# A change to a kernel

A Trainium2 kernel in raw Bass. Each change is traced through the code before it is run; then its result is given, and at the end why.

## The inputs

From the reference program:

~~~python
kernel_name = 'mk_prb_d2_jaxref_r8_2739e7'
~~~

The reference program's inputs, by name, type and shape:

~~~text
L0_attn_hidden_states: float32 [4, 512, 256]
L0_attn_w_qkv: float32 [768, 256]
L0_attn_b_qkv: float32 [768]
L0_attn_w_out: float32 [256, 256]
L0_attn_b_out: float32 [256]
L0_ffn_gate_weight: float32 [16, 256]
L0_ffn_w_gate: float32 [16, 256, 176]
L0_ffn_w_up: float32 [16, 256, 176]
L0_ffn_w_down: float32 [16, 176, 256]
L0_ffn_ws_gate: float32 [256, 352]
L0_ffn_ws_up: float32 [256, 352]
L0_ffn_ws_down: float32 [352, 256]
L1_attn_w_qkv: float32 [384, 256]
L1_attn_b_qkv: float32 [384]
L1_attn_w_out: float32 [256, 256]
L1_attn_b_out: float32 [256]
L1_ffn_W1: float32 [7, 256, 256]
L1_ffn_Wg: float32 [7, 256, 256]
L1_ffn_W2: float32 [7, 256, 256]
L1_ffn_Ws1: float32 [256, 256]
L1_ffn_Wsg: float32 [256, 256]
L1_ffn_Ws2: float32 [256, 256]
L1_ffn_gate_w: float32 [256, 7]
L1_ffn_gate_b: float32 [7]
L1_ffn_biases: float32 [7]
~~~

## The kernel

This version passes the check below. Parts that the changes do not touch are left out, as marked.

~~~python
import concourse.bass as bass
from concourse import mybir
from contextlib import ExitStack
P = 128
B, S, H = 4, 512, 256
T = B * S
TT = T // P
KH = H // P
QT = S // P
E0, TOP0, F0, FS0 = 16, 4, 176, 352
E1, TOP1, F1 = 7, 3, 256
NE, TOP, F = (E0, E1), (TOP0, TOP1), (F0, F1)
# ... lines 13 to 16 left out
WD = 2 * KH * P + H
# ... lines 18 to 20 left out
WE1 = KH * 2 * WD
NCH1 = (E1 + 1) * KH
NFS0, NFS1 = 3, F1 // P
NG, R, HD = 8, 4, 8
# ... lines 25 to 39 stand in the diff
    with ctx:
        i32, u32 = mybir.dt.int32, mybir.dt.uint32
        def place(name, col, shape, dt=f32):
            return nc.alloc_sbuf_tensor_at(name, shape, dt, offset=SBUF0 + 4 * col)
        def sem(name):
            return ctx.enter_context(nc.semaphore(name))
        SM, M = 4096, 6688
        x = place("x", 0, [P, TT, H])
        const = place("const", SM, [P, CF])
        bias = place("bias", SM + 832, [P, BF])
        st = place("st", SM + 1368, [P, TT, 6])
        mv = place("mv", SM + 1464, [P, TT, 2])
        zero = place("zero", SM + 1496, [P, 2])
# ... lines 53 to 55 left out
        slot = [place(f"slot{l}", SM + 2144 + 64 * l, [P, TT * TOP[l]], i32) for l in range(2)]
# ... lines 57 to 61 left out
        xt0, xn0, aw0, work0 = M + 2960, M + 11152, M + 15280, M + 19440
        stg0, buf0 = M + 34816, M + 38464
        xn1, xt1, aw1, on1 = M + 20528, M + 24656, M + 34912, M + 40576
        rt1 = on1 + 2048
# ... lines 66 to 73 stand in the diff
            e, k = NE[l], TOP[l]
            shapes = {"r8": [TT, 8], "m8": [TT, 8], "i8": [TT, 8], "fi": [TT, k], "oh": [TT, k, e], "mask": [TT, e],
                      "tmp": [TT, k, e], "scan0": [25, e], "scan1": [25, e], "base": [TT, e], "cmpb": [2 * NPAIR[l] * e]}
            return {n: place(f"{n}_{l}", cols[n], [P] + s, u32 if n == "i8" else f32) for n, s in shapes.items()}
# ... lines 78 to 96 left out
        hb = [place(f"hb{l}", a + 3592, [P, 2, F1]) for l, (a, c) in enumerate(two)]
        hbh = [place(f"hbh{l}", c, [P, 2, 2 * KH, P], f32r) for l, (a, c) in enumerate(two)]
        hbl = [place(f"hbl{l}", c + 1024, [P, 2, 2 * KH, P], f32r) for l, (a, c) in enumerate(two)]
        yb = [place(f"yb{l}", c + 2048, [P, 2, 2, H]) for l, (a, c) in enumerate(two)]
        yg = [place(f"yg{l}", M, [P, B, TOP[l], QT, H]) for l in range(2)]
        shared = (work0 + 4608, M + 12288)
        hs_hi = [place(f"hs_hi{l}", c, [P, 4, S], f32r) for l, c in enumerate(shared)]
        hs_lo = [place(f"hs_lo{l}", c + 2048, [P, 4, S], f32r) for l, c in enumerate(shared)]
        sgs = [place(f"sgs{l}", c + 4096, [P, 2, S]) for l, c in enumerate(shared)]
# ... lines 106 to 114 stand in the diff
        fills = const[:, CF0 + 2 * P + 96:CF0 + 2 * P + 96 + NJ]
        token = const[:, CF - 5 - TT:CF - 5]
        choice = const[:, CF - 5:CF - 1]
        upper = const[:, CF - 1:CF]
        bq0, bq1 = bias[:, 0:6], bias[:, 6:9]
        gate_b, route_b = bias[:, 9:9 + E1], bias[:, 9 + E1:9 + 2 * E1]
        bo = [bias[:, BF - (2 - i) * H:BF - (1 - i) * H] for i in range(2)]
        def carve(tensor):
            at = [0]
            def take(*shape):
                n = 1
                for s in shape:
                    n *= s
                ap = tensor[:, at[0]:at[0] + n]
                at[0] += n
                if len(shape) == 2:
                    ap = ap.rearrange("p (a b) -> p a b", b=shape[1])
                if len(shape) == 3:
                    ap = ap.rearrange("p (a b c) -> p a b c", b=shape[1], c=shape[2])
                return ap
            return take
        def attention_weights(l, aw, nq, ng):
            take = carve(awr[l])
            a = [take(aw), take(aw)]
            q0, o0 = KH * ng, KH * ng + KH * nq
            return [(w[:, q0:o0].rearrange("p (k n) -> p k n", k=KH),
# ... lines 141 to 149 stand in the diff
        v_hi, v_lo = tr(QT, H), tr(QT, H)
        p_hi, p_lo = tr(QT, S), tr(QT, S)
        c_hi, c_lo = tr(KH, S), tr(KH, S)
        vt = tf(KH, S)
        prob = tf(QT, S)
        sm = tf(4, QT)
        work_r1, work_f1 = place("work_r1", M, [P, 13824], f32r), place("work_f1", M + 13824, [P, 6704])
        tr, tf = carve(work_r1), carve(work_f1)
        qc_hi, qc_lo = tr(KH, S), tr(KH, S)
        kc_hi, kc_lo = tr(S), tr(S)
        qs = [tr(S) for _ in range(2)]
        qm = [tr(S) for _ in range(2)]
        km = [tr(R, S) for _ in range(4)]
        mz = tr(QT, R, 32)
        kv = tf(S)
        va = tf(QT, NG, 32)
        pt = [tf(R, S) for _ in range(2)]
# ... lines 167 to 173 stand in the diff
        s_raw, s_split, s_wh = sem("s_raw"), sem("s_split"), sem("s_wh")
        s_dve, s_xb, s_ve, s_rt = sem("s_dve"), sem("s_xb"), sem("s_ve"), sem("s_rt")
        s_xn, s_xnT, s_xh, s_xl = sem("s_xn"), sem("s_xnT"), sem("s_xh"), sem("s_xl")
        s_lg, s_ex, s_exd, s_lc = sem("s_lg"), sem("s_ex"), sem("s_exd"), sem("s_lc")
        a_pj, a_hi, a_lo, a_vt, a_vx = sem("a_pj"), sem("a_hi"), sem("a_lo"), sem("a_vt"), sem("a_vx")
        a_vh, a_vl, a_sc, a_m, a_n = sem("a_vh"), sem("a_vl"), sem("a_sc"), sem("a_m"), sem("a_n")
        a_e, a_r, a_p, a_pt, a_ph, a_pl = (sem(n) for n in ("a_e", "a_r", "a_p", "a_pt", "a_ph", "a_pl"))
        a_cx, a_ch, a_cl, a_o, a_y = (sem(n) for n in ("a_cx", "a_ch", "a_cl", "a_o", "a_y"))
        f_gu, f_s, f_h, f_hi, f_lo, f_dn, f_y = (sem(n) for n in ("f_gu", "f_s", "f_h", "f_hi", "f_lo", "f_dn", "f_y"))
        s_out = sem("s_out")
        m_mask, m_pre, m_tot, m_slot = (sem(n) for n in ("m_mask", "m_pre", "m_tot", "m_slot"))
        m_init, m_dc, m_scat = sem("m_init"), sem("m_dc"), sem("m_scat")
        m_ws, m_wsh, m_wsl = sem("m_ws"), sem("m_wsh"), sem("m_wsl")
        w_raw, w_hi, w_pool = [sem(f"w_raw{i}") for i in range(3)], sem("w_hi"), sem("w_pool")
        m_raw, m_whi, m_wlo, m_ps = [sem(f"m_raw{i}") for i in range(4)], sem("m_whi"), sem("m_wlo"), sem("m_ps")
        m_xb, m_st = ([sem(f"{n}{i}") for i in range(2)] for n in ("m_xb", "m_st"))
        m_ix, m_tx, m_xh, m_xl = (sem(n) for n in ("m_ix", "m_tx", "m_xh", "m_xl"))
        m_u, m_sg, m_h, m_pad = sem("m_u"), sem("m_sg"), sem("m_h"), sem("m_pad")
        m_th, m_hh, m_hl, m_d, m_y = (sem(n) for n in ("m_th", "m_hh", "m_hl", "m_d", "m_y"))
        m_yg, m_fin = [sem(f"m_yg{b}") for b in range(B)], sem("m_fin")
# ... lines 194 to 203 left out
        def scattered(l, n):
            return n + l * 16 * TT * TOP0
        def choices(l, n):
            return 2 * (n + l * TOP0)
# ... lines 208 to 214 stand in the diff
        b_nh, b_nl, b_o, b_y = (sem(n) for n in ("b_nh", "b_nl", "b_o", "b_y"))
        xg = [nc.dram_tensor(f"xg{l}", (ROWS[l], HX), f32, kind="Internal").ap() for l in range(2)]
        yk = [nc.dram_tensor(f"yk{l}", (TOP[l] * T + PAD, H), f32, kind="Internal").ap() for l in range(2)]
        block = ctx.enter_context(nc.Block())
        SPLIT_A0, SPLIT_A1 = 1, 3
        def expert0(e):
            return wexp[0][:, e * WE0:(e + 1) * WE0]
        def xt_bank(layer, b, k):
            return 2 * k + b if layer == 1 and b < 2 else 2 * b + k
# ... lines 224 to 236 stand in the diff
                sp.dma_start(x[:, b * QT:(b + 1) * QT, :],
                             x_in[b * S:(b + 1) * S, :].rearrange("(p t) h -> p t h", t=QT)).then_inc(s_x[b], 16)
            sp.dma_start(const[:], const_in).then_inc(s_c, 16)
            sp.dma_start(bias[:], bias_in).then_inc(s_c, 16)
            sp.dma_start(raw0[:], aw0_in).then_inc(s_raw, 16)
            sp.dma_start(ws_raw[:], ws0_in.rearrange("(f p) c -> p f c", p=P)).then_inc(m_ws, 16)
            sp.wait_ge(s_split, SPLIT_A0)
            for l in range(2):
                n = ROWS[l] // PAD
                sp.dma_start(xg[l].rearrange("(n p) h -> n p h", p=PAD),
                             pad_in[l * PAD:(l + 1) * PAD, :].unsqueeze(0).broadcast_to([n, PAD, HX])).then_inc(m_init, 16)
            def load_expert(e):
                if e >= 3:
                    sp.wait_ge(w_pool, e - 2)
                sp.dma_start(stage0[:, e % 3, :], moe0_in[e * P:(e + 1) * P, :]).then_inc(w_raw[e % 3], 16)
            def load_pair(l, j):
                if j >= 2:
                    sp.wait_ge(m_tx, pairs(l, j - 1))
                    sp.wait_ge(m_ix, pairs(l, j - 1))
                sp.dma_start(xb[l][:, j % 2], xg[l][j * 2 * P:(j + 1) * 2 * P, :].rearrange("(n p) h -> p n h", p=P)
                             ).then_inc(m_xb[j % 2], 16)
            def load_results(l, b, k):
                r = k * T + b * S
                sp.dma_start(yg[l][:, b, k], yk[l][r:r + S, :].rearrange("(p t) h -> p t h", t=QT)).then_inc(m_yg[b], 16)
            for e in range(4):
                load_expert(e)
            sp.wait_ge(m_scat, scattered(0, 16 * TT * TOP0))
# ... lines 264 to 268 left out
            for j in range(2, NPAIR[0]):
# ... lines 270 to 272 left out
                if j == 12:
                    sp.wait_ge(w_pool, E0)
                    sp.dma_start(raw1[0][:], aw1_in[:, 0:AWA]).then_inc(s_raw, 16)
                    sp.dma_start(raw1[1][:], aw1_in[:, AWA:AW1]).then_inc(s_raw, 16)
            for i in range(2):
                sp.wait_ge(m_st[i], pairs_by_two(0, 32, NPAIR[0] // 2))
# ... lines 279 to 290 stand in the diff
            for n in range(4):
                load_weights(n)
            sp.wait_ge(m_scat, scattered(1, 16 * TT * TOP1))
            sp.wait_ge(b_nt, 2 * B)
# ... lines 295 to 303 left out
            for i in range(2):
                sp.wait_ge(m_st[i], pairs_by_two(1, 32, len(range(i, NPAIR[1], 2))))
# ... lines 306 to 308 left out
            for b in range(B):
                sp.wait_ge(f_y, batches(1, b + 1))
                sp.wait_ge(m_fin, b + 1)
                sp.dma_start(out[b * S:(b + 1) * S, :].rearrange("(p t) h -> p t h", t=QT),
                             x[:, b * QT:(b + 1) * QT, :]).then_inc(s_out, 16)
            sp.wait_ge(s_out, 16 * B)
        @block.gpsimd
        def _(pool):
            nc.gpsimd.memset(zero[:, 0:1], 0.0).then_inc(s_zero, 1)
            nc.gpsimd.memset(zero[:, 1:2], -0.5).then_inc(s_zero, 1)
# ... lines 319 to 321 left out
            def root(layer, b):
                pool.wait_ge(s_ve, layer * B + b + 1)
                nc.gpsimd.tensor_tensor(rs[:, 2, b * QT:(b + 1) * QT], rs[:, 0, b * QT:(b + 1) * QT],
                                        zero[:, 1:2].broadcast_to([P, QT]), ALU.pow).then_inc(s_rt, 1)
            for b in range(B):
                root(0, b)
            def add_bias(layer):
                pool.wait_ge(s_xn, (layer + 1) * TT)
                nc.gpsimd.tensor_tensor(x[:], x[:], bo[layer].unsqueeze(1).broadcast_to([P, TT, H]),
                                        ALU.add).then_inc(s_xb, 1)
            def dispatch(l, n):
# ... lines 333 to 337 left out
                if t == 0:
# ... lines 339 to 342 left out
                    nc.gpsimd.tensor_tensor(column(0), token, choice[:, k:k + 1].broadcast_to([P, TT]), ALU.add).then_inc(m_dc, 1)
                    high(column(1), wk[l][:].rearrange("p (t k) -> p t k", k=TOP[l])[:, :, k]).then_inc(m_dc, 1)
                    pool.wait_ge(m_dc, choices(l, k + 1))
                at = t * TOP[l] + k
# ... lines 347 to 361 left out
            def add_results(l, b):
                pool.wait_ge(m_yg[b], 16 * (TOP[l] + l * TOP0))
                for k in (0, 2) if l == 0 else (1,):
                    nc.gpsimd.tensor_tensor(yg[l][:, b, k], yg[l][:, b, k], yg[l][:, b, k + 1], ALU.add).then_inc(m_ps, 1)
# ... lines 366 to 377 left out
            for j in range(NPAIR[0]):
# ... lines 379 to 381 left out
                if j == 16:
                    for i, c in enumerate((slice(0, AWA), slice(AWA, AW1))):
                        pool.wait_ge(s_wh, 2 + i)
                        nc.gpsimd.tensor_tensor(awr[1][:, AW1 + c.start:AW1 + c.stop], raw1[i][:],
                                                awr[1][:, c].bitcast(f32), ALU.subtract).then_inc(s_split, 1)
            for b in range(B):
                add_results(0, b)
# ... lines 389 to 400 stand in the diff
                    return w[:, 0:WD], w[:, WD:2 * WD]
# ... lines 402 to 408 stand in the diff
                    if 0 <= u < TT:
                        for i in range(TOP1):
                            dispatch(1, u * TOP1 + i)
# ... lines 412 to 422 left out
        def _(pe):
# ... lines 424 to 427 left out
            def tokens_t(layer, b):
                pe.wait_ge(s_xn, layer * TT + (b + 1) * QT)
                for k in range(KH):
                    for t in range(QT):
                        ins = nc.tensor.transpose(psum[:, xt_bank(layer, b, k), t * P:(t + 1) * P],
                                                  xn[layer][:, b * QT + t, k * P:(k + 1) * P], ident)
                    ins.then_inc(s_xnT, 1)
            def logits(layer, b, o):
                gate_hi, gate_lo = (w0_hi[2], w0_lo[2]) if layer == 0 else (w1_hi[2], w1_lo[2])
                tok = slice(b * S, (b + 1) * S)
                for k in range(KH):
                    ins = mm3(o, gate_hi[k], gate_lo[k], xt_hi[layer][:, k, tok], xt_lo[layer][:, k, tok], k == 0, k == KH - 1)
                ins.then_inc(s_lg, 1)
# ... lines 441 to 485 left out
            def pair_up(l, j, off):
# ... lines 487 to 490 left out
                for i in range(2):
                    o = psum[:, 2 * (j % 2) + i, 0:width]
                    for c in range(KH):
                        at = (c * width, WR0 + c * width) if l == 0 else (2 * c * WD, (2 * c + 1) * WD)
# ... lines 495 to 609 left out
            pe.wait_ge(s_split, SPLIT_A0)
# ... lines 611 to 640 left out
            tokens_t(1, 0)
            NP, NQ = NG * QT * R, NG * QT
            def project(n, b1, o):
                for i in range(KH):
                    ins = mm3(o, w1_hi[0][:, i, n * P:(n + 1) * P], w1_lo[0][:, i, n * P:(n + 1) * P],
                              xt_hi[1][:, i, bass.ts(b1, S)], xt_lo[1][:, i, bass.ts(b1, S)], i == 0, i == KH - 1)
                ins.then_inc(b_pj, 1)
            def values_by_key(o):
# ... lines 649 to 662 stand in the diff
                t, r = i // R, i % R
                nc.tensor.matmul(psum[:, 1 + i % 2, :], qs[g % 2][:, t * P:(t + 1) * P],
                                 km[g % 4][:, r, :], start=True, stop=True).then_inc(b_sn, 1)
            def scores_t(b, g, i):
# ... lines 667 to 672 left out
                ins.then_inc(b_st, 1)
            def values(b, g, t):
# ... lines 675 to 691 left out
                    ins = nc.tensor.transpose(psum[:, 0, t * P:(t + 1) * P],
                                              mz[:, t].rearrange("p r c -> p (r c)").bitcast(f32), ident)
                ins.then_inc(b_mt, 1)
# ... lines 695 to 707 stand in the diff
                        values(b, s - 2, QT - 2 + i // 2)
# ... lines 709 to 719 stand in the diff
                        pe.wait_ge(b_qm, b * NG + s)
                    if back:
                        if i in TRANSPOSED:
# ... lines 723 to 753 stand in the diff
                        pe.wait_ge(s_xl, 2 * B + (6 if n < 2 else 8))
                        logits(1, n, psum[:, 4 + n, :])
                if not front:
                    values(b, s - 1, QT - 2)
                    values(b, s - 1, QT - 1)
            def sequence(b, last):
                for s in range(2, NG + (1 if last else 2)):
                    stage(b, s, last)
                if last:
                    pe.wait_ge(b_on, b * NG + NG)
                    outputs_t(b, NG - 1)
            tokens_t(1, 1)
            tokens_t(1, 2)
            pe.wait_ge(s_split, SPLIT_A1)
            pe.wait_ge(s_xl, 2 * B + 2)
            project(2, 0, psum[:, 0, :])
# ... lines 770 to 785 stand in the diff
            stage(0, 1, False)
            sequence(0, False)
            with pe.Fori(1, B - 1) as b:
                sequence(b, False)
            sequence(B - 1, True)
            pe.wait_ge(b_on, B * NG + 1)
# ... lines 792 to 817 left out
        def _(act):
            def copy(o, i):
                return nc.scalar.copy(o, i)
            def high_parts(layer, b):
                for k in range(KH):
                    act.wait_ge(s_xnT, layer * 2 * B + b * KH + k + 1)
                    copy(xt_hi[layer][:, k, b * S:(b + 1) * S], psum[:, xt_bank(layer, b, k), :]).then_inc(s_xh, 1)
            def normalised(layer, b):
                act.wait_ge(s_nm, layer * B + b + 1)
                for t in range(b * QT, (b + 1) * QT):
                    nc.scalar.activation(xn[layer][:, t, 0:H], x[:, t, :], ACT.Identity, scale=rs[:, 4, t:t + 1],
                                         bias=rs[:, 7, t:t + 1]).then_inc(s_xn, 1)
            def logits(layer, b, o):
                act.wait_ge(s_lg, layer * B + b + 1)
                copy(lt[layer][:, b, :], o).then_inc(s_lt, 1)
# ... lines 833 to 835 left out
            def shared(l, nf):
                for j in range(B * nf):
# ... lines 838 to 840 left out
                    copy(hs_hi[l][:, j % 4, :], hhs[l][:, j % 2, :]).then_inc(f_hi, 1)
            def high_expert(e):
# ... lines 843 to 845 left out
                nc.scalar.activation(w[:, WR0 - H:WR0], r[:, WR0 - H:WR0], ACT.Identity, scale=upper).then_inc(w_hi, 1)
            def pair_high(l, j):
# ... lines 848 to 850 left out
                copy(xbh[l][:, j % 2].rearrange("p c t -> p (c t)"), psum[:, 4, :]).then_inc(m_xh, 1)
# ... lines 852 to 857 left out
            def hidden_high(l, j):
# ... lines 859 to 861 left out
                copy(hbh[l][:, j % 2].rearrange("p c t -> p (c t)"), psum[:, 5, :]).then_inc(m_hh, 1)
# ... lines 863 to 883 left out
            for b in range(B):
# ... lines 885 to 887 left out
                if b == 2:
                    act.wait_ge(s_raw, 16)
                    copy(awr[0][:, 0:AW0], raw0[:]).then_inc(s_wh, 1)
            def projections(b1, o0):
                for n in range(4):
                    act.wait_ge(a_pj, b1 * 6 + (n + 1))
                    nc.scalar.activation(qk_hi[:, n, :], psum[:, o0 + n, :], ACT.Identity, bias=bq0[:, n:n + 1]).then_inc(a_hi, 1)
            def values_projected(b1, o0):
                for n in (4, 5):
                    act.wait_ge(a_pj, b1 * 6 + (n + 1))
                    nc.scalar.activation(vt[:, n - 4, :], psum[:, o0 + n - 4, :], ACT.Identity, bias=bq0[:, n:n + 1]).then_inc(a_vt, 1)
            def values_by_key0(b1):
                for c in range(2):
                    act.wait_ge(a_vx, b1 * 2 + (c + 1))
                    copy(v_hi[:, 2 * c:2 * c + 2, :], psum[:, 6 + c, :].rearrange("p (t h) -> p t h", h=H)).then_inc(a_vh, 1)
            def attention0(b, last):
# ... lines 904 to 909 left out
                for t in range(QT):
                    act.wait_ge(a_pt, b * QT + (t + 1))
                    copy(p_hi[:, :, t * P:(t + 1) * P], psum[:, 4 + t, :].rearrange("p (c q) -> p c q", q=P)).then_inc(a_ph, 1)
                if not last:
                    values_projected(b + 1, 2)
                for c in range(KH):
                    act.wait_ge(a_cx, b * 2 + (c + 1))
                    copy(c_hi[:, c, :], psum[:, c, :]).then_inc(a_ch, 1)
# ... lines 918 to 921 left out
            for f in range(NFS0):
                copy(w_shared[0][f][:, 0, :], ws_raw[:, f, :]).then_inc(m_wsh, 1)
# ... lines 924 to 947 left out
            def more_experts(j):
                for e in {0: (9, 10), 1: (11,), 2: (12, 13), 3: (14,), 4: (15,)}.get(j, ()):
                    high_expert(e)
                if j == 18:
                    act.wait_ge(s_raw, 3 * 16)
                    for i, c in enumerate((slice(0, AWA), slice(AWA, AW1))):
                        copy(awr[1][:, c], raw1[i][:]).then_inc(s_wh, 1)
            routed(0, more_experts)
            for i in range(2):
                act.wait_ge(m_st[i], pairs_by_two(0, 32, NPAIR[0] // 2))
            for b in range(B):
# ... lines 959 to 987 stand in the diff
                    if isinstance(b, int) and (b, s, t) == (0, 2, 1):
                        gating_exp(E1, 2, TT)
                    if back:
                        g = s - 1
                        for h in range(2):
                            act.wait_ge(b_st, b * (2 * NG * QT) + ((g * QT + t) * 2 + h + 1))
                            if g * QT + t >= 2:
# ... lines 995 to 1019 stand in the diff
            normalised(1, B - 2)
            high_parts(1, 1)
            compact(2, 0, psum[:, 0, :], 0)
# ... lines 1023 to 1037 stand in the diff
                stage(0, s, False)
            with act.Fori(1, B - 1) as b:
                for s in range(2, NG + 2):
                    stage(b, s, False)
            for s in range(2, NG + 1):
                stage(B - 1, s, True)
            def weights_high(n):
# ... lines 1045 to 1051 left out
                copy(o, stage1[:, n % 4, :]).then_inc(m_whi, 1)
            act.wait_ge(m_scat, scattered(1, 16 * TT * TOP1))
            for n in range(2 * B):
                act.wait_ge(b_nt, n + 1)
                b, k = n // KH, n % KH
                copy(on_hi[:, k, b * S:(b + 1) * S], psum[:, n, :]).then_inc(b_nh, 1)
# ... lines 1058 to 1066 left out
        def _(dve):
# ... lines 1068 to 1073 left out
            def moments(layer, b):
# ... lines 1075 to 1081 left out
                v.tensor_scalar(rs[:, 0, tiles], mv[:, tiles, 1], EPS, None, ALU.add).then_inc(s_ve, 1)
            def root(layer, b):
# ... lines 1084 to 1090 left out
                v.scalar_tensor_tensor(out=rs[:, 7, tiles], in0=mv[:, tiles, 0], scalar=-1.0, in1=rstd,
                                       op0=ALU.mult, op1=ALU.mult).then_inc(s_nm, 1)
# ... lines 1093 to 1098 left out
            def take_logits(layer, ne):
                dve.wait_ge(s_lx, layer + 1)
                logits = psum[:, 4:8, :].rearrange("p b (t e) -> p (b t) e", e=P)[:, :, 0:ne]
                if layer == 0:
                    v.tensor_copy(lg[:, :, 0:ne], logits).then_inc(s_lc, 1)
                else:
                    v.tensor_tensor(lg[:, :, 0:ne], logits, gate_b.unsqueeze(1).broadcast_to([P, TT, ne]),
                                    ALU.add).then_inc(s_lc, 1)
# ... lines 1107 to 1168 left out
            def slot_steps(l):
# ... lines 1170 to 1228 left out
                at = q["cmpb"][0:1, :].rearrange("p (b e) -> p b e", e=e)
# ... lines 1230 to 1298 left out
            def projections(b1, o0):
                for n in range(4):
                    dve.wait_ge(a_hi, b1 * 4 + (n + 1))
                    v.scalar_tensor_tensor(out=qk_lo[:, n, :], in0=psum[:, o0 + n, :], scalar=bq0[:, n:n + 1],
                                           in1=qk_hi[:, n, :].bitcast(f32), op0=ALU.add, op1=ALU.subtract).then_inc(a_lo, 1)
# ... lines 1304 to 1311 left out
            dve.wait_ge(s_wh, 1)
            v.tensor_tensor(awr[0][:, AW0:2 * AW0], raw0[:], awr[0][:, 0:AW0].bitcast(f32),
                            ALU.subtract).then_inc(s_split, 1)
# ... lines 1315 to 1335 left out
            def values_by_key0(b1):
                for c in range(2):
                    dve.wait_ge(a_vh, b1 * 2 + (c + 1))
                    v.tensor_tensor(v_lo[:, 2 * c:2 * c + 2, :], psum[:, 6 + c, :].rearrange("p (t h) -> p t h", h=H),
                                    v_hi[:, 2 * c:2 * c + 2, :].bitcast(f32), ALU.subtract).then_inc(a_vl, 1)
            def attention0(b, last):
                for t in range(QT):
# ... lines 1343 to 1345 left out
                    v.tensor_scalar(sm[:, 1, t:t + 1], sm[:, 0, t:t + 1], -1.0 / 16.0, None, ALU.mult).then_inc(a_n, 1)
                for t in range(QT):
# ... lines 1348 to 1350 left out
                    v.tensor_scalar(prob[:, t, :], prob[:, t, :], sm[:, 3, t:t + 1], None, ALU.mult).then_inc(a_p, 1)
# ... lines 1352 to 1381 left out
                    low_parts(1, b - 2)
            root(1, B - 1)
            def clear():
                then(v.memset(va[:], 0.0))
# ... lines 1386 to 1393 stand in the diff
                else:
                    v.tensor_tensor(kc_lo[:], kv[:], kc_hi[:].bitcast(f32), ALU.subtract).then_inc(b_lo, 1)
            def values_by_key(b1, o):
                dve.wait_ge(b_vt, b1 + 1)
                v.tensor_copy(va[:, :, :, 0:HD], o.rearrange("p (t c) -> p t c", c=P)[:, :, 64:128]
                              .rearrange("p t (g d) -> p t g d", d=HD)).then_inc(b_va, 1)
            def normalise(b, g):
                dve.wait_ge(b_ox, b * NG + (g + 1))
                o = psum[:, 0, :].rearrange("p (q c) -> p q c", c=32)
                v.reciprocal(rec[:].unsqueeze(2), o[:, :, HD:HD + 1]).then_inc(b_rc, 1)
                dve.wait_ge(b_rc, b * NG + (g + 1))
                v.tensor_tensor(on[:, bass.ts(b, QT), g * 32:(g + 1) * 32].rearrange("p t (r d) -> p t r d", d=HD),
                                o[:, :, 0:HD].rearrange("p (t r) d -> p t r d", r=R),
                                rec[:].rearrange("p (t r) -> p t r", r=R).unsqueeze(3).broadcast_to([P, QT, R, HD]),
                                ALU.mult).then_inc(b_on, 1)
            def stage(b, s, last):
                front, following = not (last and s == NG), not last and s >= 1
                turn = turns(s, following)
                first = isinstance(b, int) and b == 0
                for i in range(QT * R):
# ... lines 1414 to 1419 left out
                    if i == turn["maxima"] + 1 and s >= 1:
                        dve.wait_ge(b_mt, b * NG + s)
                        v.tensor_tensor(qm[(s - 1) % 2], psum[:, 0, :], qs[(s - 1) % 2].bitcast(f32),
                                        ALU.add).then_inc(b_qm, 1)
                    if front:
                        dve.wait_ge(b_sn, b * NP + (s * QT * R + i + 1))
# ... lines 1426 to 1433 stand in the diff
                    dve.wait_ge(b_mx, b * NP + (s + 1) * QT * R)
                    if s >= 1:
                        dve.wait_ge(b_mt, b * NG + s)
                    m = mx[:, s % 2, :].unsqueeze(2)
                    z = mz[:].rearrange("p t r c -> p (t r) c")
                    v.tensor_scalar(z[:, :, 24:25], m, -1.0, None, ALU.mult).then_inc(b_m1, 1)
# ... lines 1440 to 1447 stand in the diff
            compact(1, 0, psum[:, 1, :], 2)
            v.memset(rec[:], 0.0).then_inc(b_on, 1)
            values_by_key(0, psum[:, 3, :])
# ... lines 1451 to 1454 left out
            take_logits(1, E1)
# ... lines 1456 to 1492 left out
def kernel(**inputs):
# ... lines 1494 to 1497 left out
    zeros = lambda *s: np.zeros(s, np.float32)
# ... lines 1499 to 1502 left out
    aw0 = np.concatenate([halves(a["L0_ffn_gate_weight"].T), halves(a["L0_attn_w_qkv"].T),
                          halves(a["L0_attn_w_out"].T)], 1)
    gate1 = np.concatenate([a["L1_ffn_gate_w"], zeros(H, 1)], 1)
    aw1 = np.concatenate([halves(gate1), halves(a["L1_attn_w_qkv"].T), halves(a["L1_attn_w_out"].T)], 1)
# ... lines 1507 to 1521 left out
    moe0 = moe0.reshape(E0 * P, WR0)
    pad = zeros(2 * PAD, HX)
    for l in range(2):
        pad[l * PAD:(l + 1) * PAD, H] = TOP[l] * T + np.arange(PAD)
# ... lines 1526 to 1546 stand in the diff
    const[:, CF0 + 2 * P + 16:CF0 + 2 * P + 96] = np.arange(80)
    const[:, CF0 + 2 * P + 96:CF0 + 2 * P + 96 + NJ] = np.arange(NJ) * P
    const[:, CF0 + 2 * P + 96] = -1.0
    const[:, CF - 5 - TT:CF - 5] = np.arange(TT) // QT * S + np.arange(P)[:, None] * QT + np.arange(TT) % QT
    const[:, CF - 5:CF - 1] = np.arange(4) * T
    const[64:P, CF - 1] = 1.0
    for e in range(E0):
        const[:, P + 1 + e * E0:P + 1 + e * E0 + e] = 1.0
    for e in range(E1):
        const[:, P + 1 + E0 * E0 + e * E1:P + 1 + E0 * E0 + e * E1 + e] = 1.0
    bias = np.concatenate([columns(a["L0_attn_b_qkv"]), columns(a["L1_attn_b_qkv"]),
                           np.broadcast_to(a["L1_ffn_gate_b"], (P, E1)),
# ... lines 1559 to 1565 stand in the diff
    for name, value in host.items():
        arrays[f"in_{name}"] = np.ascontiguousarray(value)
        args.append(nc.dram_tensor(f"in_{name}", value.shape, mybir.dt.float32, kind="ExternalInput").ap())
    args.append(nc.dram_tensor("out_0", (T, H), mybir.dt.float32, kind="ExternalOutput").ap())
    program(nc, *args)
    r = run_bass_kernel_spmd(nc, [arrays], core_ids=[0])
    return r.results[0]["out_0"].reshape(B, S, H)
~~~

## The check

Each version is built for the chip and then run in the instruction-level simulator with its race detector on. The run must end, and the outputs must be finite and agree with the reference within bounds. A version can fail by a data race, a semaphore race, a deadlock, NaN or inf, wrong values, a read of memory that it has not written, or a refusal by the build. The simulator fills memory that was never written with NaN and refuses most reads of bytes that still belong to an earlier tile.

## Change 1, to the kernel above

~~~diff
--- before.py
+++ after.py
@@ -25,15 +25,13 @@
 EPS = 1e-5
 AW0 = KH * 3 * H + KH * H + KH * E0
 AW1 = KH * (H + 2 * NG * HD) + KH * H + KH * (E1 + 1)
-NSELQ = 2 * 4 * P
-NSELK = 2 * NG * P
 NJ = T // P
 CF0 = P + 1 + E0 * E0 + E1 * E1 + R
 CF = CF0 + 2 * P + 16 + 80 + NJ + TT + 4 + 1
 AWA = AW1 - KH * H
 SBUF0 = 16512
 BF = 6 + 3 + 2 * E1 + 2 * H
-def program(nc, x_in, aw0_in, aw1_in, sel_in, ws0_in, moe0_in, moe1_in, pad_in, const_in, bias_in, out):
+def program(nc, x_in, aw0_in, aw1_in, ws0_in, moe0_in, moe1_in, pad_in, const_in, bias_in, out):
     f32, f32r = mybir.dt.float32, mybir.dt.float32r
     ALU, ACT, AX = mybir.AluOpType, mybir.ActivationFunctionType, mybir.AxisListType
     ctx = ExitStack()
@@ -66,8 +64,8 @@
         xt_hi = [place(f"xt_hi{l}", c, [P, KH, T], f32r) for l, c in enumerate((xt0, xt1))]
         xt_lo = [place(f"xt_lo{l}", c + 4096, [P, KH, T], f32r) for l, c in enumerate((xt0, xt1))]
         xn = [place(f"xn{l}", c, [P, TT, HX]) for l, c in enumerate((xn0, xn1))]
-        awr = [place("aw0", aw0, [P, 2 * AW0], f32r), place("aw1", aw1, [P, 2 * AW1 + NSELQ + NSELK], f32r)]
-        raw0, raw_sel = place("raw0", stg0, [P, AW0]), place("raw_sel", on1, [P, NSELQ + NSELK])
+        awr = [place("aw0", aw0, [P, 2 * AW0], f32r), place("aw1", aw1, [P, 2 * AW1], f32r)]
+        raw0 = place("raw0", stg0, [P, AW0])
         raw1 = [place("raw1_a", buf0 + 7176, [P, AWA]), place("raw1_b", aw1 + 2 * AW1, [P, AW1 - AWA])]
         on = place("on", on1, [P, TT, H])
         def areas(l, cols):
@@ -106,9 +104,8 @@
         hhs = [place(f"hhs{l}", c + 5120, [P, 2, S]) for l, c in enumerate(shared)]
         psum = ctx.enter_context(nc.psum_tensor("psum", [P, 8, 512], f32))
         ident = const[:, 0:P]
-        kone = const[:, P:P + 1]
         low = [const[:, P + 1:P + 1 + E0 * E0], const[:, P + 1 + E0 * E0:CF0 - R]]
-        head_rows = const[:, CF0 - R:CF0]
+        max_rows = const[:, CF0 - R:CF0]
         before, ones = const[:, CF0:CF0 + P], const[:, CF0 + P:CF0 + 2 * P]
         numbers = const[:, CF0 + 2 * P:CF0 + 2 * P + 16]
         blocks = const[:, CF0 + 2 * P + 16:CF0 + 2 * P + 96]
@@ -141,9 +138,7 @@
                      w[:, o0:aw].rearrange("p (k n) -> p k n", k=KH),
                      [w[:, k * ng:k * ng + P] for k in range(KH)]) for w in a], take
         (w0_hi, w0_lo), _ = attention_weights(0, AW0, 3 * H, E0)
-        (w1_hi, w1_lo), take = attention_weights(1, AW1, H + 2 * NG * HD, E1 + 1)
-        selq = take(2, 4, P)
-        selk = take(2, NG, P)
+        (w1_hi, w1_lo), _ = attention_weights(1, AW1, H + 2 * NG * HD, E1 + 1)
         work_r0, work_f0 = place("work_r0", work0, [P, 12288], f32r), place("work_f0", work0 + 12288, [P, 3088])
         tr, tf = carve(work_r0), carve(work_f0)
         qk_hi, qk_lo = tr(4, S), tr(4, S)
@@ -167,7 +162,6 @@
         ot = tf(S)
         mx = tf(2, QT * R)
         rec = tf(QT * R)
-        ks = tf(S)
         lt = [place("lt0", buf0 + 5088, [P, B, S]), work_f1[:, 1536:1536 + T].rearrange("p (b t) -> p b t", b=B)]
         s_x, s_c = [sem(f"s_xin{b}") for b in range(B)], sem("s_c")
         s_lt, s_lx, s_zero, s_nm = (sem(n) for n in ("s_lt", "s_lx", "s_zero", "s_nm"))
@@ -208,7 +202,7 @@
         def sums(l, b):
             return b if l == 0 else 2 * B + b
         b_pj, b_kv, b_hi, b_lo, b_vt, b_va = (sem(n) for n in ("b_pj", "b_kv", "b_hi", "b_lo", "b_vt", "b_va"))
-        b_sq, b_qs, b_sk, b_ks, b_sn, b_mx = (sem(n) for n in ("b_sq", "b_qs", "b_sk", "b_ks", "b_sn", "b_mx"))
+        b_qd, b_kd, b_sn, b_mx = (sem(n) for n in ("b_qd", "b_kd", "b_sn", "b_mx"))
         b_m1, b_m2, b_mt, b_qm, b_st, b_ex = (sem(n) for n in ("b_m1", "b_m2", "b_mt", "b_qm", "b_st", "b_ex"))
         b_km = sem("b_km")
         b_pv, b_ot, b_ox, b_rc, b_on, b_nt = (sem(n) for n in ("b_pv", "b_ot", "b_ox", "b_rc", "b_on", "b_nt"))
@@ -224,13 +218,13 @@
         def routes(b, s):
             return isinstance(b, int) and b == 0 and s == NG
         def turns(s, following):
-            if following and s == NG - 1:
-                return {"maxima": 1, "project": 4, "stack_k": 7, "stack_q": 10, "outputs": 14}
+            never = QT * R
             if s == NG + 1:
-                return {"maxima": 1, "values": 4, "stack_k": 6, "stack_q": 9, "outputs": 14, "project": QT * R}
-            if following and s in (NG - 3, NG - 2):
-                return {"maxima": 1, "stack_k": 5, "stack_q": 9, "outputs": 11, "project": 13}
-            return {"maxima": 1, "stack_k": 5, "stack_q": 9, "outputs": 14, "project": QT * R}
+                return {"maxima": 1, "project": never, "values": 4, "outputs": 14}
+            if following and NG - 3 <= s < NG:
+                return {"maxima": 1, "project": 13, "values": never, "outputs": 11}
+            return {"maxima": 1, "project": never, "values": never, "outputs": 14}
+        STACKED = 3 * R * 16
         @block.sync
         def _(sp):
             for b in range(B):
@@ -279,12 +273,36 @@
             for b in range(B):
                 load_results(0, b, 0)
                 load_results(0, b, 1)
-                if b == 1:
-                    sp.dma_start(raw_sel[:], sel_in).then_inc(s_raw, 16)
+            def stack_keys(u):
+                b, g = u // NG, u % NG
+                if g == 0:
+                    sp.wait_ge(b_lo, 3 * b + (2 if b else 1))
+                if u:
+                    sp.wait_ge(b_kd, u * STACKED)
+                if u < 4:
+                    sp.wait_ge(b_km, u + 1)
+                else:
+                    sp.wait_ge(b_st, 2 * QT * (u - 3))
+                for r in range(R):
+                    for n, part in enumerate((kc_hi, kc_lo, kc_hi)):
+                        row = 32 * r + n * HD
+                        sp.dma_start(km[u % 4][row:row + HD, r, :].bitcast(f32), part[g * HD:(g + 1) * HD, :].bitcast(f32)).then_inc(b_kd, 16)
+            def stack_queries(u):
+                b, g = u // NG, u % NG
+                if g % 4 == 0:
+                    sp.wait_ge(b_lo, 3 * b + (3 if g else 1 if b else 2))
+                if u:
+                    sp.wait_ge(b_qd, u * STACKED)
+                if u >= 2:
+                    sp.wait_ge(b_qm, u - 1)
+                for r in range(R):
+                    for n, part in enumerate((qc_hi, qc_hi, qc_lo)):
+                        row, at = 32 * r + n * HD, g % 4 * 32 + r * HD
+                        sp.dma_start(qs[u % 2][row:row + HD, :].bitcast(f32), part[at:at + HD, g // 4, :].bitcast(f32)).then_inc(b_qd, 16)
+            for u in range(B * NG):
+                stack_keys(u)
+                stack_queries(u)
             def load_weights(n):
-                if n == 0:
-                    sp.wait_ge(b_sq, B * NG)
-                    sp.wait_ge(b_sk, B * NG)
                 if n >= 4:
                     sp.wait_ge(m_wlo, n - 3)
                 sp.dma_start(stage1[:, n % 4, :], moe1_in[n * P:(n + 1) * P, :]).then_inc(m_raw[n % 4], 16)
@@ -389,12 +407,9 @@
                 if b:
                     root(1, b - 1)
             root(1, B - 1)
-            def key_copies(b, g):
-                pool.wait_ge(b_ks, b * NG + (g + 1))
-                for r in range(R):
-                    ins = nc.gpsimd.tensor_tensor(km[g % 4][:, r, :], ks, head_rows[:, r:r + 1].broadcast_to([P, S]),
-                                                  ALU.mult)
-                ins.then_inc(b_km, 1)
+            for n in range(4):
+                nc.gpsimd.tensor_tensor(km[n], zero[:, 0:1].unsqueeze(2).broadcast_to([P, R, S]),
+                                        max_rows.unsqueeze(2).broadcast_to([P, R, S]), ALU.add).then_inc(b_km, 1)
             def chunk(n):
                 if n < E1 * KH:
                     w = wexp[1][:, n * 2 * WD:(n + 1) * 2 * WD]
@@ -402,7 +417,6 @@
                 return w_shared[1][n - E1 * KH][:, 0, :], w_shared[1][n - E1 * KH][:, 1, :]
             for b in range(B):
                 for g in range(NG):
-                    key_copies(b, g)
                     if b == 0 and g == 1:
                         add_bias(1)
                     u = b * NG + g - 12
@@ -649,14 +663,6 @@
                 for t in range(QT):
                     ins = nc.tensor.transpose(o[:, t * P:(t + 1) * P], kv[:, t * P:(t + 1) * P], ident)
                 ins.then_inc(b_vt, 1)
-            def stack_q(g):
-                nc.tensor.matmul(psum[:, 0, :], selq[:, 0, g % 4, :], qc_hi[:, g % NG // 4, :], start=True, stop=False)
-                nc.tensor.matmul(psum[:, 0, :], selq[:, 1, g % 4, :], qc_lo[:, g % NG // 4, :],
-                                 start=False, stop=True).then_inc(b_sq, 1)
-            def stack_k(g):
-                nc.tensor.matmul(psum[:, 0, :], selk[:, 0, g % NG, :], kc_hi[:], start=True, stop=False)
-                nc.tensor.matmul(psum[:, 0, :], selk[:, 1, g % NG, :], kc_lo[:],
-                                 start=False, stop=True).then_inc(b_sk, 1)
             def scores(b, g, i):
                 if not (isinstance(b, int) and b * NG + g == 0 and i < 2):
                     pe.wait_ge(b_mx, b * NP + (g * QT * R + i - 1))
@@ -695,13 +701,14 @@
             TRANSPOSED = (3, 4, 6, 7, 10, 11, 13, 15)
             VALUED = (8, 12)
             def stage(b, s, last):
-                front, back, stacks = not (last and s == NG), s >= 1, not (last and s >= NG - 1)
+                front, back = not (last and s == NG), s >= 1
                 following = not last and s >= 1
                 turn = turns(s, following)
                 for i in range(QT * R):
                     if i == 0:
                         if front:
-                            pe.wait_ge(b_km, b * NG + (s + 1))
+                            pe.wait_ge(b_kd, b * (NG * STACKED) + (s + 1) * STACKED)
+                            pe.wait_ge(b_qd, b * (NG * STACKED) + (s + 1) * STACKED)
                     if front:
                         scores(b, s, i)
                     if i in (0, 2) and s >= 2:
@@ -709,11 +716,9 @@
                     if i == turn["maxima"] and back:
                         if s == 2:
                             pe.wait_ge(b_on, b * NG + 1)
-                        if s <= 2:
-                            pe.wait_ge(b_qs, b * NG + (s + 1))
-                        elif not last and s in (NG - 2, NG - 1):
+                        if not last and s in (NG - 2, NG - 1, NG):
                             pe.wait_ge(b_lo, b * 3 + (s - (NG - 2) + 4))
-                        else:
+                        elif s >= 3:
                             pe.wait_ge(b_on, b * NG + (s - 1))
                         maxima_t(b, s - 1)
                     if i == TRANSPOSED[0] and back:
@@ -723,31 +728,18 @@
                             scores_t(b, s - 1, TRANSPOSED.index(i))
                         if i in VALUED:
                             values(b, s - 1, VALUED.index(i))
-                    projects = following and NG - 3 <= s < NG
-                    if i == turn["project"] and projects:
-                        if s < NG - 1:
-                            pe.wait_ge(b_on, b * NG + s)
-                        project(s - (NG - 3), b + 1, psum[:, 0, :])
+                    if i == turn["project"]:
+                        pe.wait_ge(b_on, b * NG + s)
+                        project((0, 2, 1)[s - (NG - 3)], b + 1, psum[:, 0, :])
                     if s == NG + 1 and i == turn["values"]:
                         values_by_key(psum[:, 0, :])
-                    if i == turn["stack_k"] and stacks:
-                        if projects and s == NG - 1:
-                            pe.wait_ge(b_hi, b * 3 + 6)
-                            pe.wait_ge(b_lo, b * 3 + 6)
+                    if i == turn["outputs"] and s >= 2:
                         if s == NG + 1:
                             pe.wait_ge(b_va, b + 2)
-                        stack_k(s + 1)
-                    if i == turn["stack_q"] and stacks:
-                        pe.wait_ge(b_ks, b * NG + (s + 2))
-                        stack_q(s + 1)
-                    if i == turn["outputs"] and s >= 2:
-                        if stacks:
-                            pe.wait_ge(b_qs, b * NG + (s + 2))
                         if routes(b, s):
                             pe.wait_ge(m_tot, layers(1, 1))
                         outputs_t(b, s - 2)
                     if routes(b, s) and i == 12:
-                        pe.wait_ge(b_qs, b * NG + (s + 2))
                         prefix(1, 0)
                     if s == 0 and i in (3, 6, 9, 12):
                         n = (3, 6, 9, 12).index(i)
@@ -770,16 +762,10 @@
             project(0, 0, psum[:, 2, :])
             pe.wait_ge(s_xl, 2 * B + 4)
             project(1, 0, psum[:, 1, :])
-            pe.wait_ge(b_lo, 1)
-            pe.wait_ge(s_wh, 4)
-            stack_k(0)
             pe.wait_ge(b_kv, 1)
             values_by_key(psum[:, 3, :])
-            pe.wait_ge(b_ks, 1)
+            tokens_t(1, B - 1)
             pe.wait_ge(b_lo, 3)
-            stack_q(0)
-            tokens_t(1, B - 1)
-            pe.wait_ge(b_qs, 1)
             stage(0, 0, False)
             logits_by_token(1)
             pe.wait_ge(s_lc, 2)
@@ -959,29 +945,25 @@
                 for k in (2, 3):
                     r = k * T + b * S
                     act.dma_start(yg[0][:, b, k], yk[0][r:r + S, :].rearrange("(p t) h -> p t h", t=QT)).then_inc(m_yg[b], 16)
-            def compact(n, b1, o, at=None):
-                act.wait_ge(b_pj, b1 * 3 + ((n if at is None else at) + 1))
+            def compact(n, b1, o, at):
+                act.wait_ge(b_pj, b1 * 3 + (at + 1))
+                if not (isinstance(b1, int) and b1 == 0):
+                    if n < 2:
+                        act.wait_ge(b_qd, b1 * (NG * STACKED) - (1 - n) * (NG // 2) * STACKED)
+                    else:
+                        act.wait_ge(b_kd, b1 * (NG * STACKED))
                 if n < 2:
                     nc.scalar.activation(qc_hi[:, n, :], o, ACT.Identity, bias=bq1[:, n:n + 1]).then_inc(b_hi, 1)
                 else:
                     nc.scalar.activation(kv[:], o, ACT.Identity, bias=bq1[:, 2:3]).then_inc(b_kv, 1)
                     nc.scalar.activation(kc_hi[:], o, ACT.Identity, bias=bq1[:, 2:3]).then_inc(b_hi, 1)
-            def stack_q(b, g):
-                act.wait_ge(b_sq, b * NG + (g + 1))
-                copy(qs[g % 2], psum[:, 0, :]).then_inc(b_qs, 1)
-            def stack_k(b, g):
-                act.wait_ge(b_sk, b * NG + (g + 1))
-                if g >= 1:
-                    act.wait_ge(b_km, b * NG + g)
-                nc.scalar.activation(ks, psum[:, 0, :], ACT.Identity, bias=kone).then_inc(b_ks, 1)
             def outputs(b, g):
                 act.wait_ge(b_pv, b * (NG * QT) + (g + 1) * QT)
                 if g >= 1:
                     act.wait_ge(b_ox, b * NG + g)
                 copy(ot[:], psum[:, 7, :]).then_inc(b_ot, 1)
             def stage(b, s, last):
-                back, stacks = s >= 1, not (last and s >= NG - 1)
-                following = not last and s >= 1
+                back, following = s >= 1, not last and s >= 1
                 if s >= 2:
                     outputs(b, s - 2)
                 for t in range(QT):
@@ -995,25 +977,10 @@
                                 act.wait_ge(b_pv, b * (NG * QT) + (g * QT + t - 1))
                             nc.scalar.activation(pt[t % 2][:, 2 * h:2 * h + 2, :], psum[:, 3 + 2 * h:5 + 2 * h, :],
                                                  ACT.Exp, scale=float(HD) ** -0.5).then_inc(b_ex, 1)
-                    if following and s == NG - 1:
-                        if t == 0:
-                            compact(2, b + 1, psum[:, 0, :])
-                        if t == 1:
-                            stack_k(b, s + 1)
-                        if t == 2:
-                            stack_q(b, s + 1)
-                    elif stacks:
-                        if t == 0:
-                            stack_k(b, s + 1)
-                        if t == 1:
-                            stack_q(b, s + 1)
-                        if t == 2 and following and s in (NG - 3, NG - 2):
-                            compact(s - (NG - 3), b + 1, psum[:, 0, :])
+                    if t == 2 and following and NG - 3 <= s < NG:
+                        compact((0, 2, 1)[s - (NG - 3)], b + 1, psum[:, 0, :], s - (NG - 3))
                 if last and s == NG:
                     outputs(b, s - 1)
-            act.wait_ge(s_split, SPLIT_A1)
-            act.wait_ge(s_raw, 4 * 16)
-            copy(awr[1][:, 2 * AW1:2 * AW1 + NSELQ + NSELK], raw_sel[:]).then_inc(s_wh, 1)
             normalised(1, 0)
             normalised(1, 1)
             high_parts(1, 0)
@@ -1023,15 +990,9 @@
             compact(0, 0, psum[:, 2, :], 1)
             high_parts(1, 2)
             normalised(1, B - 1)
-            stack_k(0, 0)
             compact(1, 0, psum[:, 1, :], 2)
-            stack_q(0, 0)
             high_parts(1, 3)
-            logits(1, 0, psum[:, 4, :])
-            stack_k(0, 1)
-            logits(1, 1, psum[:, 5, :])
-            stack_q(0, 1)
-            for b in range(2, B):
+            for b in range(B):
                 logits(1, b, psum[:, 4 + b, :])
             stage(0, 1, False)
             for s in range(2, NG + 2):
@@ -1386,8 +1347,8 @@
                 v.memset(va[:, :, :, HD:HD + 1], 1.0)
                 then(v.memset(mz[:].bitcast(mybir.dt.uint32), 0))
             NP = NG * QT * R
-            def compact(n, b1, o, at=None):
-                dve.wait_ge(b_hi, b1 * 3 + ((n if at is None else at) + 1))
+            def compact(n, b1, o, at):
+                dve.wait_ge(b_hi, b1 * 3 + (at + 1))
                 if n < 2:
                     v.scalar_tensor_tensor(out=qc_lo[:, n, :], in0=o, scalar=bq1[:, n:n + 1],
                                            in1=qc_hi[:, n, :].bitcast(f32), op0=ALU.add, op1=ALU.subtract).then_inc(b_lo, 1)
@@ -1426,8 +1387,6 @@
                         v.reduce_max(mx[:, s % 2, i:i + 1], psum[:, 1 + i % 2, :], AX.X).then_inc(b_mx, 1)
                     if s == NG + 1 and i == turn["values"] + 1:
                         values_by_key(b + 1, psum[:, 0, :])
-                    if following and i == turn["project"] + 2 and s == NG - 1:
-                        compact(2, b + 1, psum[:, 0, :])
                     if i == turn["outputs"] + 1 and s >= 2:
                         normalise(b, s - 2)
                 if front:
@@ -1440,8 +1399,8 @@
                     dve.wait_ge(b_m1, b * NG + (s + 1))
                     v.scalar_tensor_tensor(out=z[:, :, 25:26], in0=m, scalar=-1.0, in1=z[:, :, 24:25].bitcast(f32),
                                            op0=ALU.mult, op1=ALU.subtract).then_inc(b_m2, 1)
-                if following and s in (NG - 3, NG - 2):
-                    compact(s - (NG - 3), b + 1, psum[:, 0, :])
+                if following and NG - 3 <= s < NG:
+                    compact((0, 2, 1)[s - (NG - 3)], b + 1, psum[:, 0, :], s - (NG - 3))
             compact(2, 0, psum[:, 0, :], 0)
             compact(0, 0, psum[:, 2, :], 1)
             clear()
@@ -1526,21 +1485,10 @@
     experts1 = np.concatenate([a["L1_ffn_W1"], a["L1_ffn_Wg"], a["L1_ffn_W2"]], 2).reshape(E1 * KH * P, WD)
     shared1 = shared(a["L1_ffn_Ws1"], a["L1_ffn_Wsg"], a["L1_ffn_Ws2"])
     moe1 = np.concatenate([experts1, shared1], 0)
-    selq, selk = zeros(P, 2, 4, P), zeros(P, 2, NG, P)
-    for r in range(R):
-        for d in range(HD):
-            for slot, part in enumerate((0, 0, 1)):
-                for j in range(4):
-                    selq[j * 32 + r * HD + d, part, j, 32 * r + slot * HD + d] = 1.0
-            for slot, part in enumerate((0, 1, 0)):
-                for g in range(NG):
-                    selk[g * HD + d, part, g, 32 * r + slot * HD + d] = 1.0
-    sel = np.concatenate([selq.reshape(P, -1), selk.reshape(P, -1)], 1)
     const = zeros(P, CF)
     const[:, 0:P] = np.eye(P, dtype=np.float32)
     for r in range(R):
-        const[32 * r:32 * r + 32, CF0 - R + r] = 1.0
-        const[32 * r + 3 * HD:32 * r + 3 * HD + 2, P] = 1.0
+        const[32 * r + 3 * HD:32 * r + 3 * HD + 2, CF0 - R + r] = 1.0
     const[:, CF0:CF0 + P] = np.triu(np.ones((P, P), np.float32), 1)
     const[:, CF0 + P:CF0 + 2 * P] = 1.0
     const[:, CF0 + 2 * P:CF0 + 2 * P + 16] = np.arange(16)
@@ -1559,7 +1507,7 @@
                            np.broadcast_to(a["L1_ffn_biases"], (P, E1)),
                            np.broadcast_to(a["L0_attn_b_out"], (P, H)),
                            np.broadcast_to(a["L1_attn_b_out"], (P, H))], 1)
-    host = {"x": a["L0_attn_hidden_states"].reshape(T, H), "aw0": aw0, "aw1": aw1, "sel": sel,
+    host = {"x": a["L0_attn_hidden_states"].reshape(T, H), "aw0": aw0, "aw1": aw1,
             "ws0": ws0, "moe0": moe0, "moe1": moe1, "pad": pad, "const": const, "bias": bias}
     nc = bacc.Bacc("TRN2", target_bir_lowering=False, num_devices=1)
     arrays, args = {}, []
~~~

### Trace

1. Hunks in order.
- Constants: `NSELQ`, `NSELK`, `sel_in` removed.
- `aw1` shrinks to `2 * AW1`; `raw_sel` removed.
- `kone` removed; `head_rows` renamed `max_rows`; `selq`, `selk`, `ks` removed.
- `b_sq, b_qs, b_sk, b_ks` replaced by `b_qd, b_kd`.
- `turns` rewritten; `STACKED = 3 * 4 * 16 = 192`.
- SP: new `stack_keys`, `stack_queries`: SBUF to SBUF DMAs into `km[u % 4]`, `qs[u % 2]`, 32 rounds; the `n == 0` waits of `load_weights` removed.
- Pool: `key_copies` replaced by four fills of `km[n]`, each +1 on `b_km`.
- PE: `stack_q`, `stack_k` removed; waits on `b_kd`, `b_qd`; projection order (0, 2, 1); prologue waits changed.
- ACT: `compact` waits on `b_qd`/`b_kd`; stacks and the `sel` copy removed; logits loop from 0.
- DVE: `compact` calls in the new order.
- Host: `sel` removed; `max_rows` holds ones on rows 32r+24, 32r+25.

2. Operand legality. `km`, `qs`, `qc_*`, `kc_*` are carved from `work_r1`, float32r. The Trainium skill, DMA: Bandwidth & Descriptors, says a cast needs the GpSimd queue and a float32r destination always casts. Both sides here carry `.bitcast(f32)`, so the SP DMAs are plain copies of shape [8, 512] on each side, partitions in dim 0. Whether the build accepts a float32r matmul operand written through an f32 view, the Trainium skill does not say. The Pool fill has shapes [128, 4, 512] on all three operands, all SBUF, and `zero[:, 0:1]` and `const` were written in the opening lines of Pool and SP.

3. Who writes `qs`? The old writer was `copy(qs[g % 2], psum[:, 0, :])`, all 128 partitions; `selq` had zero columns for rows 32r+24 to 32r+31, so those rows received 0.0. The new writer has `row = 32 * r + n * HD` with n in 0..2 and 8 rows each:
- r = 0: rows 0-7, 8-15, 16-23
- r = 1: rows 32-55
- r = 2: rows 64-87
- r = 3: rows 96-119

Rows 24-31, 56-63, 88-95, 120-127 of `qs[0]` and `qs[1]` get no DMA. The diff adds an initial fill for `km` and none for `qs`. DVE's `clear()` prints memsets of `va` and `mz` only. Under the name `qs`, those 32 partitions have no writer in the new version.

4. Who reads them? `scores`: `nc.tensor.matmul(psum[:, 1 + i % 2, :], qs[g % 2][:, t * P:(t + 1) * P], km[g % 4][:, r, :], ...)`. The stationary operand spans all 128 partitions. The first call is `stage(0, 0, False)`, i = 0, t = 0: `qs[0][:, 0:128]`. DVE reads the full tile too: `v.tensor_tensor(qm[(s - 1) % 2], psum[:, 0, :], qs[(s - 1) % 2].bitcast(f32), ALU.add)`.

5. What lies in those bytes? Carving `work_r1` from column M: `qc_hi` 0-1024, `qc_lo` 1024-2048, `kc_hi` 2048-2560, `kc_lo` 2560-3072, `qs[0]` 3072-3584, `qs[1]` 3584-4096, `qm` 4096-5120, `km` 5120-13312, `mz` 13312-13824. Columns 3072-4096 are `yg[0][:, 0, 3]`, loaded by `act.dma_start(yg[0][:, b, k], ...)` for k = 3, b = 0, on all partitions. So the 32 unwritten partitions still belong to `yg0`. The simulator refuses such a read. Were it let through, `km` rows 32r+24, 32r+25 hold 1.0, so stale layer-0 expert results would enter the scores and `qm` in place of 0.

6. Does anything fail before that read? `km` fill against `yg0`: `km[0..3]` covers `yg0` batches 1, 2 and the first 1024 columns of batch 3. On Pool the fill follows `add_results(0, 3)` and `root(1, B - 1)`, which waits `s_ve >= 8`, raised by DVE `moments(1, 3)`. The lines of DVE that consume `yg0` are left out; the old `key_copies` stood at the same place behind a later wait (`b_ks`). The wait on `s_ve` 8 follows the last batch's `x`, which needs its results, so the printed lines show no open race here.

7. First SP rounds. Prologue order of `b_lo`: 1 = `kc` (n = 2), 2 = `qc[0]`, 3 = `qc[1]`. u = 0: keys wait `b_lo >= 1`, `b_km >= 1`; queries wait `b_lo >= 2`. `b_lo` follows `dve.wait_ge(b_hi, ...)`, so the hi parts are complete as well. The writes to `qs[0]` over `yg0` batch 0 come after `b_lo` 2, which lies behind layer-1 projection of batch 0. u = 4: queries wait `b_lo >= 3`. u = 8 (b = 1): order is now `qc[0]` = 4, `kc` = 5, `qc[1]` = 6; keys wait 3+2 = 5, queries 3+1 = 4; u = 12 waits 6. These agree.

8. Shared DMA semaphores. Twelve DMAs per round give 192. Round u is issued only after `sp.wait_ge(b_kd, u * STACKED)`, so no two rounds are in flight on one semaphore, and each waiter asks for a whole multiple of 192. PE stage (0, 0) waits 192 on both; (0, 8) waits 9·192, round u = 8. ACT for b1 = 1: n = 0 waits 1536 − 768 = 768 (rounds 0-3, the readers of `qc[0]`), n = 1 and n = 2 wait 1536. Each value is reached by one set of increments only.

9. Slot reuse and progress. `qs[u % 2]` waits `b_qm >= u - 1`, raised in stage u−1 at i = 2, after PE's `maxima_t` at i = 1, which follows the scores of stage u−2. PE needs round u at stage u. `km[u % 4]` waits `b_st >= 8(u - 3)`: u = 4 needs the 8 `scores_t` of group 0, made in stage 1. ACT's `compact(2, 1, ...)` in stage 6 needs `b_kd` 1536, round 7, which needs `b_st` 32 (stage 4) and SP past queries 6 (`b_qm` 5, stage 5). No cycle appears. SP reaches `load_weights(0)` after round 31; the dropped `b_sq`/`b_sk` waits have no reader left to cover, since the `sel` area is gone.

10. PE prologue. Dropped: `s_wh >= 4` (guarded `sel` only), `b_lo >= 1`, `b_ks`, `b_qs`. `tokens_t(1, 3)` writes banks 6 and 7 (`2 * b + k`), not banks 0-3. `pe.wait_ge(b_lo, 3)` precedes the scores into banks 1 and 2, which closes their reuse after the projections. Bank 0 at s = 8: `b_lo >= b * 3 + 6` covers the third compact; at s = 9 `outputs_t` waits `b_va >= b + 2`. The waits inside `maxima_t` and `outputs_t` are left out.

11. Weighing. The semaphore arithmetic closes. The gap in `qs` is certain on every schedule: at the first `scores` matmul, partitions 24-31, 56-63, 88-95, 120-127 of `qs[0]` have no writer under that name and hold `yg0` data. A build refusal over the f32 views of float32r operands would come earlier but rests on no printed rule; a race of the `km` fill rests on unprinted lines. The forecast is a refused read of bytes belonging to an earlier tensor, with wrong values as the fallback if the read is let through.

Verdict before the run: it reads memory that it has not written, or goes out of bounds (chance of passing: 4 in 100).

### Result

The version read memory that it had not written, or went out of bounds.

~~~text
RuntimeError: Attempt to read data for sbuf tensor work_r1_140 (id: 97) accessed memory that's potentially conflicting with
  - yg0_128 (line 41, 
~~~

## Trying a fix

Steps 3 to 5 found it: the read through `work_r1_140` meets bytes of `yg0_128`, matching the `qs` rows 32r+24 to 32r+31 that no DMA writes. The message is cut after "line 41,". Both `qs` slots need zeros before their first stacking DMAs.

~~~diff
--- before.py
+++ after.py
@@ -281,5 +281,5 @@
                     sp.wait_ge(b_kd, u * STACKED)
                 if u < 4:
-                    sp.wait_ge(b_km, u + 1)
+                    sp.wait_ge(b_km, u + 3)
                 else:
                     sp.wait_ge(b_st, 2 * QT * (u - 3))
@@ -408,4 +408,7 @@
                     root(1, b - 1)
             root(1, B - 1)
+            for n in range(2):
+                nc.gpsimd.tensor_tensor(qs[n], zero[:, 0:1].broadcast_to([P, S]),
+                                        zero[:, 0:1].broadcast_to([P, S]), ALU.add).then_inc(b_km, 1)
             for n in range(4):
                 nc.gpsimd.tensor_tensor(km[n], zero[:, 0:1].unsqueeze(2).broadcast_to([P, R, S]),
~~~

Pool zeroes both `qs` slots before the four `km` fills, and SP waits for `b_km` of 3 to 6, so each first DMA follows its fills. The later DMAs leave the zero rows alone. The fills sit behind the wait of `root(1, B - 1)`, so batch 0 of `yg0` is likely finished. The main risk is a second fault in left-out waits that were tuned to the removed stacking steps. Chance of passing: 72 in 100.

The patched version passed the check.

The pass confirms that with zeros in the uncovered rows of both `qs` slots the whole check is met; the patched version was not run on a chip. It cures the fault and keeps the SP stacking. The added order is small: key round 0 needs one `km` fill, but its count of 3 also waits for both `qs` fills. That batch 0 of `yg0` is finished by then rests partly on left-out DVE lines.

## Why change 1 failed

The rule is the checker's, stated with the check: most reads may not meet bytes that still belong to an earlier tensor. Before the change, `copy(qs[g % 2], psum[:, 0, :])` kept it: the copy wrote all 128 partitions, with zeros from `selq` in the rows that the SP DMAs now leave out. The message names no instruction; the first `scores` matmul is the likely reader.

Harm on a chip is not shown (not run). `max_rows` puts 1.0 on rows 32r+24 and 32r+25 of `km[:, r, :]`, so the stale values enter the scores and, through `qm`, the exponent. Finite stale values add the same amount for every key of one query and head, and `normalise` divides by the sum taken through the 1.0 column of `va`, so by the printed lines they would cancel apart from rounding. Parts of `scores_t` and `values` are left out.

The trace in hindsight. Steps 3 to 5 decided it and hold. Step 11's fallback of wrong values is not supported: finite stale rows shift all keys of a query and head alike, and `normalise` divides such a shift out. Step 6 is loose in one place: `km` starts at column 5120, so it misses the first 1024 columns of batch 1.

The runs settle step 2's doubt for the SP DMAs here: the build accepted their f32 views of float32r tiles. The patched version keeps the `km` fills after `root(1, B - 1)`, so step 6's possible race was not reported in the simulator; that step rested on left-out DVE lines. Step 10 rested on the left-out waits in `maxima_t` and `outputs_t`.

To carry over. When a full-tile write is replaced by DMAs into row slices, list the partitions the slices cover against those each reader spans. Give the rows that are read but not covered an ordered initial fill, or keep the reads off them, above all where the tile is placed over an earlier tensor's bytes.
